# A change to a kernel

A Trainium2 kernel in raw Bass. Each change is traced through the code before it is run; then its result is given, and at the end why.

## The inputs

From the reference program:

~~~python
kernel_name = 'mk_dlrm_tower_d1_rec_r8_61b547'
~~~

The reference program's inputs, by name, type and shape:

~~~text
dense_ctx: float32 [2048, 16]
ids: int32 [2048, 40]
tbl_0: float32 [12500, 32]
tbl_1: float32 [1000, 32]
tbl_2: float32 [12500, 32]
tbl_3: float32 [12500, 32]
tbl_4: float32 [12500, 32]
tbl_5: float32 [1000, 32]
tbl_6: float32 [1000, 32]
tbl_7: float32 [1250, 32]
tbl_8: float32 [12500, 32]
tbl_9: float32 [12500, 32]
tbl_10: float32 [125000, 32]
tbl_11: float32 [12500, 32]
tbl_12: float32 [125000, 32]
tbl_13: float32 [12500, 32]
tbl_14: float32 [12500, 32]
tbl_15: float32 [1250, 32]
tbl_16: float32 [125000, 32]
tbl_17: float32 [12500, 32]
tbl_18: float32 [1250, 32]
tbl_19: float32 [12500, 32]
tbl_20: float32 [12500, 32]
tbl_21: float32 [125000, 32]
tbl_22: float32 [1250, 32]
tbl_23: float32 [1250, 32]
tbl_24: float32 [125000, 32]
tbl_25: float32 [1250, 32]
tbl_26: float32 [1250, 32]
tbl_27: float32 [1000, 32]
tbl_28: float32 [125000, 32]
tbl_29: float32 [12500, 32]
tbl_30: float32 [1000, 32]
tbl_31: float32 [1250, 32]
tbl_32: float32 [1000, 32]
tbl_33: float32 [12500, 32]
tbl_34: float32 [1250, 32]
tbl_35: float32 [1250, 32]
tbl_36: float32 [12500, 32]
tbl_37: float32 [1250, 32]
tbl_38: float32 [1000, 32]
tbl_39: float32 [12500, 32]
W_top1: float32 [796, 512]
b_top1: float32 [512]
W_top2: float32 [512, 256]
b_top2: float32 [256]
W_top3: float32 [256, 1]
L0_rec_W: float32 [780, 32, 32]
~~~

## The kernel

This version passes the check below.

~~~python
from contextlib import ExitStack
import numpy as np
import concourse.bass as bass
from concourse import mybir
F32 = mybir.dt.float32
F32R = mybir.dt.float32r
I32 = mybir.dt.int32
ALU = mybir.AluOpType
ACT = mybir.ActivationFunctionType
P = 128
FIELDS = 40
E = 32
PER = P // E
GROUPS = FIELDS // PER
NB = 256
TILES = NB // P
HALF = 2
QUADS = 4
UNITS = []
for _c in range(GROUPS):
    _n = PER * (_c + 1) - (1 if _c else 0)
    UNITS += [(_c, list(range(_s, min(_s + 4, _n)))) for _s in range(0, _n, 4)]
NU = len(UNITS)
UNIT_END = [sum(1 for c, _ in UNITS if c <= g) for g in range(GROUPS)]
BATCHES = (NU + 1) // 2
Z_SLOTS = E // PER
Z_BANKS = -(-BATCHES // Z_SLOTS)
ROW_SLOTS = 5
assert NU % 2 == 1 and GROUPS % 2 == 0 and GROUPS % ROW_SLOTS == 0 and Z_BANKS % 2 == 0
LEAD = 5
W_TILES = sum(PER * (c + 1) for c in range(GROUPS))
DENSE_AT = 16
def tile_of(c, i):
    return PER * c * (c + 1) // 2 + i
def steps_of(last):
    steps, pending = [], []
    def red(b):
        steps.extend(pending)
        pending.clear()
        steps.append(("red", b))
        if b % Z_SLOTS == Z_SLOTS - 1 or b == BATCHES - 1:
            pending.append(("layer1", b // Z_SLOTS))
    n = 0
    for c in range(GROUPS):
        count = UNIT_END[c] - n
        for at in range(count):
            if at == max(0, count - LEAD) and not (last and c == GROUPS - 1):
                steps.append(("turn", c + 1))
            steps.append(("gen", n))
            if n >= 3 and n % 2:
                red((n - 3) // 2)
            n += 1
    red(BATCHES - 2)
    red(BATCHES - 1)
    return steps + pending + [("layer2", 0), ("layer3", 0)]
def tower_kernel(nc, ids, tables, w_lay, w1_lay, b1, w2, b2, w3, dense_t, ident_in, select_in, out):
    batch = ids.shape[0]
    chunks = batch // NB
    H1, H2 = w2.shape
    M1, M2 = H1 // P, H2 // P
    KB = 2 * Z_BANKS
    PIECE = 10 * P
    pieces = W_TILES * P // PIECE
    GATHER = 16 * PER * TILES
    STACK = 16 * PER * QUADS
    MISC = 2 * GROUPS + M2 + 1
    ids_v = ids.rearrange("(k t p) f -> k p t f", t=TILES, p=P)
    out_v = out.rearrange("(k b) o -> k o b", b=NB)
    dense_v = dense_t.rearrange("d (k b) -> k d b", b=NB)
    with ExitStack() as ctx:
        def sb(name, shape, dt=F32):
            return ctx.enter_context(nc.sbuf_tensor(name, shape, dt))
        def ps(name, shape):
            return ctx.enter_context(nc.psum_tensor(name, shape, F32))
        def sem(name):
            return ctx.enter_context(nc.semaphore(name))
        w_stack = sb("w_stack", [P, W_TILES * P], F32R)
        v_stack = sb("v_stack", [P, FIELDS, NB], F32R)
        idx = sb("idx", [P, TILES, FIELDS], I32)
        rows = sb("rows", [P, ROW_SLOTS, TILES, P])
        e_t = sb("e_t", [P, 2, NB])
        parts = sb("parts", [P, 2, 2, NB], F32R)
        prod = sb("prod", [P, 3, 4 * NB])
        w1_sb = sb("w1_sb", [P, KB, H1])
        w2_sb = sb("w2_sb", [P, M1, H2])
        w3_sb = sb("w3_sb", [P, M2])
        b1_sb = sb("b1_sb", [P, M1])
        b2_sb = sb("b2_sb", [P, M2])
        ident = sb("ident", [P, P])
        select = sb("select", [P, Z_SLOTS, E])
        y_sb = sb("y_sb", [1, NB])
        late = sb("late", [P, 2 * PIECE])
        z_sb = late[:, 0:4 * NB].rearrange("p (s b) -> p s b", s=2)
        h1_sb = late[:, 4 * NB:(4 + M1) * NB].rearrange("p (m b) -> p m b", m=M1)
        h2_sb = late[:, (4 + M1) * NB:(4 + M1 + M2) * NB].rearrange("p (m b) -> p m b", m=M2)
        t_ps = ps("t_ps", [P, 2, 4 * NB])
        z_ps = ps("z_ps", [P, HALF * NB])
        h1_ps = ps("h1_ps", [P, M1, NB])
        misc_ps = ps("misc_ps", [P, 2 * NB])
        w_loaded = [sem(f"w_loaded{b}") for b in range(2)]
        w_rounded = sem("w_rounded")
        w_split = sem("w_split")
        consts = sem("consts")
        idx_loaded = [sem(f"idx_loaded{c}") for c in range(GROUPS)]
        gathered = [sem(f"gathered{c}") for c in range(GROUPS)]
        group_begun = sem("group_begun")
        turned = sem("turned")
        misc_read = sem("misc_read")
        split_done = sem("split_done")
        stacked = [sem(f"stacked{c}") for c in range(GROUPS)]
        gen_done = sem("gen_done")
        mult_done = sem("mult_done")
        red_done = sem("red_done")
        z_read = sem("z_read")
        dense_loaded = sem("dense_loaded")
        layer1_done = sem("layer1_done")
        h1_ready = sem("h1_ready")
        layer2_done = sem("layer2_done")
        layer3_done = sem("layer3_done")
        stored = sem("stored")
        CONSTS = 16 * 7
        block = ctx.enter_context(nc.Block())
        def per_chunk(eng, body):
            with eng.Fori(0, chunks - 1) as k:
                body(k, False)
            body(chunks - 1, True)
        @block.sync
        def _(sp):
            for c in range(GROUPS):
                fs = slice(PER * c, PER * c + PER)
                sp.dma_start(idx[:, :, fs], ids_v[0, :, :, fs]).then_inc(idx_loaded[c], 16)
            with sp.Fori(0, pieces // 2) as n:
                for b in range(2):
                    sp.wait_ge(w_split, 2 * n + b - 1 if b else 2 * n)
                    for q in range(QUADS):
                        sp.dma_start(late[E * q:E * q + E, b * PIECE:(b + 1) * PIECE],
                                     w_lay[:, bass.ds((2 * n + b) * PIECE, PIECE)]).then_inc(w_loaded[b], 16)
            def body(k, last):
                for c in range(GROUPS):
                    if c == 0:
                        sp.wait_ge(gen_done, k * NU)
                    sp.wait_ge(split_done, k * GROUPS + c + 1)
                    for a in range(PER):
                        for q in range(QUADS):
                            sp.dma_start(v_stack[E * q:E * q + E, PER * c + a, :].bitcast(F32),
                                         parts[E * a:E * a + E, c % 2, q % 2, :].bitcast(F32)).then_inc(stacked[c], 16)
                    if not last:
                        sp.wait_ge(gathered[c], (k + 1) * GATHER)
                        fs = slice(PER * c, PER * c + PER)
                        sp.dma_start(idx[:, :, fs], ids_v[k + 1, :, :, fs]).then_inc(idx_loaded[c], 16)
            per_chunk(sp, body)
        @block.gpsimd
        def _(pool):
            def body(k, first):
                for c in range(GROUPS):
                    pool.wait_ge(idx_loaded[c], (k + 1) * 16)
                    if not first or c >= ROW_SLOTS:
                        pool.wait_ge(turned, k * GROUPS + c + 1 - ROW_SLOTS)
                    pool.sem_inc(group_begun, 1)
                    for f in range(PER * c, PER * c + PER):
                        for t in range(TILES):
                            pool.indirect_dma_start(
                                out=rows[:, c % ROW_SLOTS, t, E * (f % PER):E * (f % PER) + E], out_offset=None,
                                in_=tables[f],
                                in_offset=bass.IndirectOffsetOnAxis(ap=idx[:, t, f:f + 1], axis=0),
                            ).then_inc(gathered[c], 16)
            body(0, True)
            with pool.Fori(1, chunks) as k:
                body(k, False)
        @block.scalar
        def _(act):
            act.dma_start(ident[:, :], ident_in).then_inc(consts, 16)
            act.dma_start(select[:, :, :], select_in).then_inc(consts, 16)
            act.dma_start(b1_sb[:, :], b1).then_inc(consts, 16)
            act.dma_start(b2_sb[:, :], b2).then_inc(consts, 16)
            act.dma_start(w3_sb[:, :], w3).then_inc(consts, 16)
            act.dma_start(w2_sb[:, :, :], w2.rearrange("(m p) n -> p m n", p=P)).then_inc(consts, 16)
            act.dma_start(w1_sb[:, :, :], w1_lay).then_inc(consts, 16)
            with act.Fori(0, pieces // 2) as n:
                for b in range(2):
                    act.wait_ge(w_loaded[b], (n + 1) * 16 * QUADS)
                    nc.scalar.copy(w_stack[:, bass.ds((2 * n + b) * PIECE, PIECE)],
                                   late[:, b * PIECE:(b + 1) * PIECE]).then_inc(w_rounded, 1)
            act.wait_ge(consts, CONSTS)
            def turn(k, c):
                at = c % GROUPS
                act.wait_ge(turned, k * GROUPS + c + 1)
                if c >= 2:
                    act.wait_ge(stacked[c - 2], (k + 1) * STACK)
                elif c == 1:
                    act.wait_ge(stacked[GROUPS - 1], k * STACK)
                if c >= 1:
                    act.wait_ge(mult_done, k * NU + (UNIT_END[c - 2] if c >= 2 else 0))
                nc.scalar.copy(parts[:, at % 2, 0, :], misc_ps[:, 0:NB]).then_inc(misc_read, 1)
                nc.scalar.copy(e_t[:, at % 2, :], misc_ps[:, 0:NB]).then_inc(misc_read, 1)
            def body(k, last):
                short = 2 if last else 0
                for kind, n in steps_of(last):
                    if kind == "turn":
                        turn(k, n)
                    elif kind == "red" and (n % Z_SLOTS == Z_SLOTS - 1 or n == BATCHES - 1):
                        zb = n // Z_SLOTS
                        act.wait_ge(red_done, k * NU + min(2 * n + 2, NU))
                        act.wait_ge(layer1_done, k * Z_BANKS + max(0, zb - 1))
                        if zb == 0:
                            act.wait_ge(w_split, pieces)
                        nc.scalar.copy(z_sb[:, zb % 2, :], z_ps[:, :]).then_inc(z_read, 1)
                        if zb == Z_BANKS - 1:
                            act.wait_ge(z_read, k * Z_BANKS + zb + 1)
                            act.dma_start(z_sb[DENSE_AT:DENSE_AT + dense_t.shape[0], zb % 2, NB:2 * NB],
                                          dense_v[k]).then_inc(dense_loaded, 16)
                    elif kind == "layer2":
                        act.wait_ge(layer1_done, (k + 1) * Z_BANKS)
                        for m in range(M1):
                            nc.scalar.activation(h1_sb[:, m, :], h1_ps[:, m, :], ACT.Relu,
                                                 bias=b1_sb[:, m:m + 1]).then_inc(h1_ready, 1)
                        act.wait_ge(layer2_done, k + 1)
                        for m in range(M2):
                            nc.scalar.activation(h2_sb[:, m, :], misc_ps[:, m * NB:(m + 1) * NB], ACT.Relu,
                                                 bias=b2_sb[:, m:m + 1]).then_inc(misc_read, 1)
                    elif kind == "layer3":
                        act.wait_ge(layer3_done, k + 1)
                        act.wait_ge(stored, k * 16)
                        nc.scalar.copy(y_sb[:, :], misc_ps[0:1, 0:NB]).then_inc(misc_read, 1)
                        act.wait_ge(misc_read, (k + 1) * MISC + 2 - short)
                        act.dma_start(out_v[k], y_sb[:, :]).then_inc(stored, 16)
            turn(0, 0)
            per_chunk(act, body)
            act.wait_ge(stored, chunks * 16)
        @block.vector
        def _(dve):
            with dve.Fori(0, pieces // 2) as n:
                for b in range(2):
                    dve.wait_ge(w_rounded, 2 * n + b + 1)
                    w_low = w_stack[P // 2:P, bass.ds((2 * n + b) * PIECE, PIECE)]
                    nc.vector.tensor_tensor(w_low, late[P // 2:P, b * PIECE:(b + 1) * PIECE],
                                            w_low.bitcast(F32), ALU.subtract).then_inc(w_split, 1)
            def lower_part(k, c):
                at = c % GROUPS
                dve.wait_ge(misc_read, k * MISC + 2 * c + 2)
                nc.vector.tensor_tensor(parts[:, at % 2, 1, :], e_t[:, at % 2, :],
                                        parts[:, at % 2, 0, :].bitcast(F32), ALU.subtract).then_inc(split_done, 1)
            def body(k, last):
                due = None
                for kind, n in steps_of(last):
                    if kind == "turn":
                        due = n
                    elif kind == "gen":
                        c, fields = UNITS[n]
                        cols = len(fields) * NB
                        dve.wait_ge(gen_done, k * NU + n + 1)
                        dve.wait_ge(red_done, k * NU + max(0, n - 2))
                        nc.vector.tensor_tensor(
                            prod[:, n % 3, 0:cols].rearrange("p (i b) -> p i b", b=NB),
                            t_ps[:, n % 2, 0:cols].rearrange("p (i b) -> p i b", b=NB),
                            e_t[:, c % 2, :].unsqueeze(1).broadcast_to([P, len(fields), NB]),
                            ALU.mult).then_inc(mult_done, 1)
                        if due is not None:
                            lower_part(k, due)
                            due = None
            lower_part(0, 0)
            per_chunk(dve, body)
        @block.tensor
        def _(pe):
            pe.wait_ge(consts, CONSTS)
            def turn(k, c):
                at = c % GROUPS
                pe.wait_ge(gathered[at], (k + (2 if c == GROUPS else 1)) * GATHER)
                if c >= 1:
                    pe.wait_ge(misc_read, k * MISC + 2 * c)
                for t in range(TILES):
                    mm = nc.tensor.transpose(misc_ps[:, t * P:(t + 1) * P], rows[:, at % ROW_SLOTS, t, :], ident[:, :])
                mm.then_inc(turned, 1)
            def body(k, last):
                short = 2 if last else 0
                for kind, n in steps_of(last):
                    if kind == "turn":
                        turn(k, n)
                    elif kind == "gen":
                        c, fields = UNITS[n]
                        if n == 0 or UNITS[n - 1][0] != c:
                            pe.wait_ge(stacked[c], (k + 1) * STACK)
                        pe.wait_ge(mult_done, k * NU + max(0, n - 1))
                        for a, i in enumerate(fields):
                            at = tile_of(c, i) * P
                            mm = nc.tensor.matmul(t_ps[:, n % 2, a * NB:(a + 1) * NB], w_stack[:, at:at + P],
                                                  v_stack[:, i, :], start=True, stop=True)
                        mm.then_inc(gen_done, 1)
                    elif kind == "red":
                        zb = n // Z_SLOTS
                        if n % Z_SLOTS == 0:
                            pe.wait_ge(z_read, k * Z_BANKS + zb)
                        units = range(2 * n, min(2 * n + 2, NU))
                        pe.wait_ge(mult_done, k * NU + units[-1] + 1)
                        for q in range(2 * len(units)):
                            u = units[q // 2]
                            cols = min(HALF * NB, len(UNITS[u][1]) * NB - (q % 2) * HALF * NB)
                            at = (q % 2) * HALF * NB
                            closes = n % Z_SLOTS == Z_SLOTS - 1 or n == BATCHES - (1 if q < 2 else 2)
                            mm = nc.tensor.matmul(z_ps[E * q:E * q + E, 0:cols], select[:, n % Z_SLOTS, :],
                                                  prod[:, u % 3, at:at + cols],
                                                  start=(n % Z_SLOTS == 0), stop=closes)
                            if q % 2:
                                mm.then_inc(red_done, 1)
                    elif kind == "layer1":
                        zb = n
                        pe.wait_ge(z_read, k * Z_BANKS + zb + 1)
                        for half in range(2):
                            kb = 2 * zb + half
                            if kb == KB - 1:
                                pe.wait_ge(dense_loaded, (k + 1) * 16)
                            for m in range(M1):
                                mm = nc.tensor.matmul(h1_ps[:, m, :], w1_sb[:, kb, m * P:(m + 1) * P],
                                                      z_sb[:, zb % 2, half * NB:(half + 1) * NB],
                                                      start=(kb == 0 and m % 2 == 0), stop=(kb == KB - 1),
                                                      skip_group_check=True)
                        mm.then_inc(layer1_done, 1)
                    elif kind == "layer2":
                        pe.wait_ge(misc_read, k * MISC + 2 * GROUPS + 2 - short)
                        pe.wait_ge(h1_ready, (k + 1) * M1)
                        for m in range(M2):
                            for j in range(M1):
                                mm = nc.tensor.matmul(misc_ps[:, m * NB:(m + 1) * NB],
                                                      w2_sb[:, j, m * P:(m + 1) * P], h1_sb[:, j, :],
                                                      start=(j == 0), stop=(j == M1 - 1))
                        mm.then_inc(layer2_done, 1)
                    elif kind == "layer3":
                        pe.wait_ge(misc_read, k * MISC + 2 * GROUPS + 2 - short + M2)
                        for j in range(M2):
                            mm = nc.tensor.matmul(misc_ps[0:1, 0:NB], w3_sb[:, j:j + 1], h2_sb[:, j, :],
                                                  start=(j == 0), stop=(j == M2 - 1))
                        mm.then_inc(layer3_done, 1)
            turn(0, 0)
            pe.wait_ge(w_split, pieces)
            per_chunk(pe, body)
def kernel(**inputs):
    import concourse.bacc as bacc
    from concourse.bass_utils import run_bass_kernel_spmd
    nc = bacc.Bacc("TRN2", target_bir_lowering=False, num_devices=1)
    arrays = {}
    def give(name, a):
        a = np.ascontiguousarray(a)
        arrays[name] = a
        return nc.dram_tensor(name, a.shape, mybir.dt.from_np(a.dtype), kind="ExternalInput").ap()
    def pair(i, j):
        return i * FIELDS - i * (i + 1) // 2 + j - i - 1
    def columns(name):
        return np.asarray(inputs[name]).reshape(-1, P).T
    w = np.asarray(inputs["L0_rec_W"])
    w_lay = np.zeros((E, W_TILES, PER, E), w.dtype)
    w_top1 = np.asarray(inputs["W_top1"])
    w1_lay = np.zeros((P, 2 * Z_BANKS, w_top1.shape[1]), w_top1.dtype)
    for n, (c, fields) in enumerate(UNITS):
        for a, i in enumerate(fields):
            batch, q = n // 2, 2 * (n % 2) + a // HALF
            for jj in range(PER):
                j = PER * c + jj
                if j > i:
                    w_lay[:, tile_of(c, i), jj, :] = w[pair(i, j)]
                    row = E * q + PER * (batch % Z_SLOTS) + jj
                    w1_lay[row, 2 * (batch // Z_SLOTS) + a % HALF] = w_top1[pair(i, j)]
    pairs = w.shape[0]
    w1_lay[DENSE_AT:DENSE_AT + w_top1.shape[0] - pairs, -1] = w_top1[pairs:]
    select = np.zeros((P, Z_SLOTS, E), np.float32)
    for s in range(Z_SLOTS):
        for p in range(P):
            select[p, s, PER * s + p // E] = 1.0
    ids = give("ids", inputs["ids"])
    tables = [give(f"tbl_{f}", inputs[f"tbl_{f}"]) for f in range(FIELDS)]
    args = [
        give("w_lay", w_lay.reshape(E, -1)), give("w1_lay", w1_lay), give("b1_lay", columns("b_top1")),
        give("W_top2", inputs["W_top2"]), give("b2_lay", columns("b_top2")), give("w3_lay", columns("W_top3")),
        give("dense_t", np.asarray(inputs["dense_ctx"]).T), give("ident_lay", np.eye(P, dtype=np.float32)),
        give("select_lay", select),
    ]
    batch = inputs["ids"].shape[0]
    out = nc.dram_tensor("y", (batch, 1), F32, kind="ExternalOutput").ap()
    tower_kernel(nc, ids, tables, *args, out)
    r = run_bass_kernel_spmd(nc, [arrays], core_ids=[0])
    return r.results[0]["y"]
~~~

## The check

Each version is built for the chip and then run in the instruction-level simulator with its race detector on. The run must end, and the outputs must be finite and agree with the reference within bounds. A version can fail by a data race, a semaphore race, a deadlock, NaN or inf, wrong values, a read of memory that it has not written, or a refusal by the build. The simulator fills memory that was never written with NaN and refuses most reads of bytes that still belong to an earlier tile.

## Change 1, to the kernel above

~~~diff
--- before.py
+++ after.py
@@ -26,33 +26,45 @@
 Z_SLOTS = E // PER
 Z_BANKS = -(-BATCHES // Z_SLOTS)
 ROW_SLOTS = 5
+UNIT_START = [0] + UNIT_END[:-1]
+LEAD = 8
+AHEAD = sum(1 for u in UNIT_START if u < LEAD)
+E_SLOTS = 5
+H2_TILES = 2
+TAIL = [("layer1", Z_BANKS - 1), ("layer2", 0), ("layer3", 0)]
+TAIL_AT = [2, 4, 6]
+assert AHEAD < E_SLOTS and GROUPS % E_SLOTS == 0
 assert NU % 2 == 1 and GROUPS % 2 == 0 and GROUPS % ROW_SLOTS == 0 and Z_BANKS % 2 == 0
-LEAD = 5
 W_TILES = sum(PER * (c + 1) for c in range(GROUPS))
 DENSE_AT = 16
 def tile_of(c, i):
     return PER * c * (c + 1) // 2 + i
-def steps_of(last):
+def steps_of(first, last):
+    turns = {}
+    for g in range(AHEAD, GROUPS + (0 if last else AHEAD)):
+        start = UNIT_START[g] if g < GROUPS else NU + UNIT_START[g - GROUPS]
+        turns.setdefault(start - LEAD, []).append(("turn", g))
+    tails = {} if first else dict(zip(TAIL_AT, TAIL))
     steps, pending = [], []
     def red(b):
         steps.extend(pending)
         pending.clear()
         steps.append(("red", b))
-        if b % Z_SLOTS == Z_SLOTS - 1 or b == BATCHES - 1:
+        if b % Z_SLOTS == Z_SLOTS - 1 and b != BATCHES - 1:
             pending.append(("layer1", b // Z_SLOTS))
-    n = 0
-    for c in range(GROUPS):
-        count = UNIT_END[c] - n
-        for at in range(count):
-            if at == max(0, count - LEAD) and not (last and c == GROUPS - 1):
-                steps.append(("turn", c + 1))
-            steps.append(("gen", n))
-            if n >= 3 and n % 2:
-                red((n - 3) // 2)
-            n += 1
+    for n in range(NU):
+        steps += turns.get(n, [])
+        steps.append(("gen", n))
+        if n >= 3 and n % 2:
+            red((n - 3) // 2)
+        if n in tails:
+            steps.append(tails[n])
     red(BATCHES - 2)
     red(BATCHES - 1)
-    return steps + pending + [("layer2", 0), ("layer3", 0)]
+    return steps
+def misc_reads(steps, until):
+    each = {"turn": 2, "layer2": H2_TILES, "layer3": 1}
+    return sum(each.get(kind, 0) for kind, _ in steps[:steps.index(until)])
 def tower_kernel(nc, ids, tables, w_lay, w1_lay, b1, w2, b2, w3, dense_t, ident_in, select_in, out):
     batch = ids.shape[0]
     chunks = batch // NB
@@ -62,8 +74,11 @@
     PIECE = 10 * P
     pieces = W_TILES * P // PIECE
     GATHER = 16 * PER * TILES
-    STACK = 16 * PER * QUADS
+    STACK = 16 * QUADS
     MISC = 2 * GROUPS + M2 + 1
+    assert M2 == H2_TILES
+    spread = nc.dram_tensor("spread", [GROUPS, P, 2, NB], F32, kind="Internal").ap()
+    spread_v = spread.rearrange("s (a e) h b -> s e a h b", e=E)
     ids_v = ids.rearrange("(k t p) f -> k p t f", t=TILES, p=P)
     out_v = out.rearrange("(k b) o -> k o b", b=NB)
     dense_v = dense_t.rearrange("d (k b) -> k d b", b=NB)
@@ -75,10 +90,10 @@
         def sem(name):
             return ctx.enter_context(nc.semaphore(name))
         w_stack = sb("w_stack", [P, W_TILES * P], F32R)
-        v_stack = sb("v_stack", [P, FIELDS, NB], F32R)
+        v_stack = sb("v_stack", [P, FIELDS - 1, NB], F32R)
         idx = sb("idx", [P, TILES, FIELDS], I32)
         rows = sb("rows", [P, ROW_SLOTS, TILES, P])
-        e_t = sb("e_t", [P, 2, NB])
+        e_t = sb("e_t", [P, E_SLOTS, NB])
         parts = sb("parts", [P, 2, 2, NB], F32R)
         prod = sb("prod", [P, 3, 4 * NB])
         w1_sb = sb("w1_sb", [P, KB, H1])
@@ -88,10 +103,10 @@
         b2_sb = sb("b2_sb", [P, M2])
         ident = sb("ident", [P, P])
         select = sb("select", [P, Z_SLOTS, E])
-        y_sb = sb("y_sb", [1, NB])
         late = sb("late", [P, 2 * PIECE])
         z_sb = late[:, 0:4 * NB].rearrange("p (s b) -> p s b", s=2)
         h1_sb = late[:, 4 * NB:(4 + M1) * NB].rearrange("p (m b) -> p m b", m=M1)
+        y_sb = h1_sb[0:1, 0, :]
         h2_sb = late[:, (4 + M1) * NB:(4 + M1 + M2) * NB].rearrange("p (m b) -> p m b", m=M2)
         t_ps = ps("t_ps", [P, 2, 4 * NB])
         z_ps = ps("z_ps", [P, HALF * NB])
@@ -107,6 +122,8 @@
         turned = sem("turned")
         misc_read = sem("misc_read")
         split_done = sem("split_done")
+        spread_out = sem("spread_out")
+        loads_begun = sem("loads_begun")
         stacked = [sem(f"stacked{c}") for c in range(GROUPS)]
         gen_done = sem("gen_done")
         mult_done = sem("mult_done")
@@ -121,33 +138,55 @@
         CONSTS = 16 * 7
         block = ctx.enter_context(nc.Block())
         def per_chunk(eng, body):
-            with eng.Fori(0, chunks - 1) as k:
-                body(k, False)
-            body(chunks - 1, True)
+            body(0, steps_of(True, False))
+            with eng.Fori(1, chunks - 1) as k:
+                body(k, steps_of(False, False))
+            body(chunks - 1, steps_of(False, True))
+        def misc_start(k):
+            return 2 * AHEAD if isinstance(k, int) and k == 0 else k * MISC + 2 * AHEAD - M2 - 1
+        def after(eng, semaphore, count):
+            if not (isinstance(count, int) and count <= 0):
+                eng.wait_ge(semaphore, count)
         @block.sync
         def _(sp):
             for c in range(GROUPS):
                 fs = slice(PER * c, PER * c + PER)
                 sp.dma_start(idx[:, :, fs], ids_v[0, :, :, fs]).then_inc(idx_loaded[c], 16)
-            with sp.Fori(0, pieces // 2) as n:
+            def load_pieces(n):
                 for b in range(2):
-                    sp.wait_ge(w_split, 2 * n + b - 1 if b else 2 * n)
+                    after(sp, w_split, 2 * n + b - 1)
                     for q in range(QUADS):
                         sp.dma_start(late[E * q:E * q + E, b * PIECE:(b + 1) * PIECE],
                                      w_lay[:, bass.ds((2 * n + b) * PIECE, PIECE)]).then_inc(w_loaded[b], 16)
-            def body(k, last):
-                for c in range(GROUPS):
-                    if c == 0:
-                        sp.wait_ge(gen_done, k * NU)
-                    sp.wait_ge(split_done, k * GROUPS + c + 1)
-                    for a in range(PER):
-                        for q in range(QUADS):
-                            sp.dma_start(v_stack[E * q:E * q + E, PER * c + a, :].bitcast(F32),
-                                         parts[E * a:E * a + E, c % 2, q % 2, :].bitcast(F32)).then_inc(stacked[c], 16)
-                    if not last:
-                        sp.wait_ge(gathered[c], (k + 1) * GATHER)
-                        fs = slice(PER * c, PER * c + PER)
-                        sp.dma_start(idx[:, :, fs], ids_v[k + 1, :, :, fs]).then_inc(idx_loaded[c], 16)
+            load_pieces(0)
+            with sp.Fori(1, pieces // 2) as n:
+                load_pieces(n)
+            def store(k, g):
+                sp.wait_ge(split_done, k * GROUPS + g + 1)
+                sp.dma_start(spread[g % GROUPS], parts[:, g % 2, :, :].bitcast(F32)).then_inc(spread_out, 16)
+            def load(k, c, last):
+                sp.wait_ge(spread_out, (k * GROUPS + c + 1) * 16)
+                used = min(PER, FIELDS - 1 - PER * c)
+                for q in range(QUADS):
+                    sp.dma_start(v_stack[E * q:E * q + E, PER * c:PER * c + used, :].bitcast(F32),
+                                 spread_v[c, :, 0:used, q % 2, :]).then_inc(stacked[c], 16)
+                if not last:
+                    sp.wait_ge(gathered[c], (k + 1) * GATHER)
+                    fs = slice(PER * c, PER * c + PER)
+                    sp.dma_start(idx[:, :, fs], ids_v[k + 1, :, :, fs]).then_inc(idx_loaded[c], 16)
+            def body(k, steps):
+                last = ("turn", GROUPS) not in steps
+                after(sp, gen_done, k * NU)
+                sp.sem_inc(loads_begun, 1)
+                for c in range(AHEAD):
+                    load(k, c, last)
+                for kind, g in steps:
+                    if kind == "turn":
+                        store(k, g)
+                        if g < GROUPS:
+                            load(k, g, last)
+            for g in range(AHEAD):
+                store(0, g)
             per_chunk(sp, body)
         @block.gpsimd
         def _(pool):
@@ -182,50 +221,53 @@
                     nc.scalar.copy(w_stack[:, bass.ds((2 * n + b) * PIECE, PIECE)],
                                    late[:, b * PIECE:(b + 1) * PIECE]).then_inc(w_rounded, 1)
             act.wait_ge(consts, CONSTS)
-            def turn(k, c):
-                at = c % GROUPS
-                act.wait_ge(turned, k * GROUPS + c + 1)
-                if c >= 2:
-                    act.wait_ge(stacked[c - 2], (k + 1) * STACK)
-                elif c == 1:
-                    act.wait_ge(stacked[GROUPS - 1], k * STACK)
-                if c >= 1:
-                    act.wait_ge(mult_done, k * NU + (UNIT_END[c - 2] if c >= 2 else 0))
-                nc.scalar.copy(parts[:, at % 2, 0, :], misc_ps[:, 0:NB]).then_inc(misc_read, 1)
-                nc.scalar.copy(e_t[:, at % 2, :], misc_ps[:, 0:NB]).then_inc(misc_read, 1)
-            def body(k, last):
-                short = 2 if last else 0
-                for kind, n in steps_of(last):
+            def turn(k, g):
+                act.wait_ge(turned, k * GROUPS + g + 1)
+                after(act, spread_out, (k * GROUPS + g - 1) * 16)
+                before = g - E_SLOTS
+                after(act, mult_done, k * NU + (UNIT_END[before] if before >= 0 else 0))
+                nc.scalar.copy(parts[:, g % 2, 0, :], misc_ps[:, 0:NB]).then_inc(misc_read, 1)
+                nc.scalar.copy(e_t[:, g % E_SLOTS, :], misc_ps[:, 0:NB]).then_inc(misc_read, 1)
+            def tail(k, step, reads):
+                if step[0] == "layer1":
+                    act.wait_ge(layer1_done, (k + 1) * Z_BANKS)
+                    after(act, stored, k * 16)
+                    for m in range(M1):
+                        nc.scalar.activation(h1_sb[:, m, :], h1_ps[:, m, :], ACT.Relu,
+                                             bias=b1_sb[:, m:m + 1]).then_inc(h1_ready, 1)
+                elif step[0] == "layer2":
+                    act.wait_ge(layer2_done, k + 1)
+                    for m in range(M2):
+                        nc.scalar.activation(h2_sb[:, m, :], misc_ps[:, m * NB:(m + 1) * NB], ACT.Relu,
+                                             bias=b2_sb[:, m:m + 1]).then_inc(misc_read, 1)
+                else:
+                    act.wait_ge(layer3_done, k + 1)
+                    nc.scalar.copy(y_sb[:, :], misc_ps[0:1, 0:NB]).then_inc(misc_read, 1)
+                    act.wait_ge(misc_read, reads + 1)
+                    act.dma_start(out_v[k], y_sb[:, :]).then_inc(stored, 16)
+            def body(k, steps):
+                for step in steps:
+                    kind, n = step
                     if kind == "turn":
                         turn(k, n)
                     elif kind == "red" and (n % Z_SLOTS == Z_SLOTS - 1 or n == BATCHES - 1):
                         zb = n // Z_SLOTS
                         act.wait_ge(red_done, k * NU + min(2 * n + 2, NU))
-                        act.wait_ge(layer1_done, k * Z_BANKS + max(0, zb - 1))
-                        if zb == 0:
+                        after(act, layer1_done, k * Z_BANKS + max(0, zb - 1))
+                        if isinstance(k, int) and k == 0 and zb == 0:
                             act.wait_ge(w_split, pieces)
                         nc.scalar.copy(z_sb[:, zb % 2, :], z_ps[:, :]).then_inc(z_read, 1)
                         if zb == Z_BANKS - 1:
                             act.wait_ge(z_read, k * Z_BANKS + zb + 1)
                             act.dma_start(z_sb[DENSE_AT:DENSE_AT + dense_t.shape[0], zb % 2, NB:2 * NB],
                                           dense_v[k]).then_inc(dense_loaded, 16)
-                    elif kind == "layer2":
-                        act.wait_ge(layer1_done, (k + 1) * Z_BANKS)
-                        for m in range(M1):
-                            nc.scalar.activation(h1_sb[:, m, :], h1_ps[:, m, :], ACT.Relu,
-                                                 bias=b1_sb[:, m:m + 1]).then_inc(h1_ready, 1)
-                        act.wait_ge(layer2_done, k + 1)
-                        for m in range(M2):
-                            nc.scalar.activation(h2_sb[:, m, :], misc_ps[:, m * NB:(m + 1) * NB], ACT.Relu,
-                                                 bias=b2_sb[:, m:m + 1]).then_inc(misc_read, 1)
-                    elif kind == "layer3":
-                        act.wait_ge(layer3_done, k + 1)
-                        act.wait_ge(stored, k * 16)
-                        nc.scalar.copy(y_sb[:, :], misc_ps[0:1, 0:NB]).then_inc(misc_read, 1)
-                        act.wait_ge(misc_read, (k + 1) * MISC + 2 - short)
-                        act.dma_start(out_v[k], y_sb[:, :]).then_inc(stored, 16)
-            turn(0, 0)
+                    elif step in TAIL:
+                        tail(k - 1, step, misc_start(k) + misc_reads(steps, step))
+            for g in range(AHEAD):
+                turn(0, g)
             per_chunk(act, body)
+            for step in TAIL:
+                tail(chunks - 1, step, misc_start(chunks) - 2 * AHEAD + misc_reads(TAIL, step))
             act.wait_ge(stored, chunks * 16)
         @block.vector
         def _(dve):
@@ -235,52 +277,81 @@
                     w_low = w_stack[P // 2:P, bass.ds((2 * n + b) * PIECE, PIECE)]
                     nc.vector.tensor_tensor(w_low, late[P // 2:P, b * PIECE:(b + 1) * PIECE],
                                             w_low.bitcast(F32), ALU.subtract).then_inc(w_split, 1)
-            def lower_part(k, c):
-                at = c % GROUPS
-                dve.wait_ge(misc_read, k * MISC + 2 * c + 2)
-                nc.vector.tensor_tensor(parts[:, at % 2, 1, :], e_t[:, at % 2, :],
-                                        parts[:, at % 2, 0, :].bitcast(F32), ALU.subtract).then_inc(split_done, 1)
-            def body(k, last):
-                due = None
-                for kind, n in steps_of(last):
+            def lower_part(k, g, reads):
+                dve.wait_ge(misc_read, reads + 2)
+                nc.vector.tensor_tensor(parts[:, g % 2, 1, :], e_t[:, g % E_SLOTS, :],
+                                        parts[:, g % 2, 0, :].bitcast(F32), ALU.subtract).then_inc(split_done, 1)
+            def body(k, steps):
+                due = []
+                for step in steps:
+                    kind, n = step
                     if kind == "turn":
-                        due = n
+                        due.append(step)
                     elif kind == "gen":
                         c, fields = UNITS[n]
                         cols = len(fields) * NB
                         dve.wait_ge(gen_done, k * NU + n + 1)
-                        dve.wait_ge(red_done, k * NU + max(0, n - 2))
+                        after(dve, red_done, k * NU + max(0, n - 2))
                         nc.vector.tensor_tensor(
                             prod[:, n % 3, 0:cols].rearrange("p (i b) -> p i b", b=NB),
                             t_ps[:, n % 2, 0:cols].rearrange("p (i b) -> p i b", b=NB),
-                            e_t[:, c % 2, :].unsqueeze(1).broadcast_to([P, len(fields), NB]),
+                            e_t[:, c % E_SLOTS, :].unsqueeze(1).broadcast_to([P, len(fields), NB]),
                             ALU.mult).then_inc(mult_done, 1)
-                        if due is not None:
-                            lower_part(k, due)
-                            due = None
-            lower_part(0, 0)
+                        for turn in due:
+                            lower_part(k, turn[1], misc_start(k) + misc_reads(steps, turn))
+                        due.clear()
+            for g in range(AHEAD):
+                lower_part(0, g, 2 * g)
             per_chunk(dve, body)
         @block.tensor
         def _(pe):
             pe.wait_ge(consts, CONSTS)
-            def turn(k, c):
-                at = c % GROUPS
-                pe.wait_ge(gathered[at], (k + (2 if c == GROUPS else 1)) * GATHER)
-                if c >= 1:
-                    pe.wait_ge(misc_read, k * MISC + 2 * c)
+            def turn(k, g, reads):
+                pe.wait_ge(gathered[g % GROUPS], (k + 1 + g // GROUPS) * GATHER)
+                after(pe, misc_read, reads)
                 for t in range(TILES):
-                    mm = nc.tensor.transpose(misc_ps[:, t * P:(t + 1) * P], rows[:, at % ROW_SLOTS, t, :], ident[:, :])
+                    mm = nc.tensor.transpose(misc_ps[:, t * P:(t + 1) * P], rows[:, g % ROW_SLOTS, t, :], ident[:, :])
                 mm.then_inc(turned, 1)
-            def body(k, last):
-                short = 2 if last else 0
-                for kind, n in steps_of(last):
+            def layer1(k, zb):
+                pe.wait_ge(z_read, k * Z_BANKS + zb + 1)
+                for half in range(2):
+                    kb = 2 * zb + half
+                    if kb == KB - 1:
+                        pe.wait_ge(dense_loaded, (k + 1) * 16)
+                    for m in range(M1):
+                        mm = nc.tensor.matmul(h1_ps[:, m, :], w1_sb[:, kb, m * P:(m + 1) * P],
+                                              z_sb[:, zb % 2, half * NB:(half + 1) * NB],
+                                              start=(kb == 0 and m % 2 == 0), stop=(kb == KB - 1),
+                                              skip_group_check=True)
+                mm.then_inc(layer1_done, 1)
+            def tail(k, step, reads):
+                if step[0] == "layer1":
+                    layer1(k, step[1])
+                elif step[0] == "layer2":
+                    pe.wait_ge(misc_read, reads)
+                    pe.wait_ge(h1_ready, (k + 1) * M1)
+                    for m in range(M2):
+                        for j in range(M1):
+                            mm = nc.tensor.matmul(misc_ps[:, m * NB:(m + 1) * NB],
+                                                  w2_sb[:, j, m * P:(m + 1) * P], h1_sb[:, j, :],
+                                                  start=(j == 0), stop=(j == M1 - 1))
+                    mm.then_inc(layer2_done, 1)
+                else:
+                    pe.wait_ge(misc_read, reads)
+                    for j in range(M2):
+                        mm = nc.tensor.matmul(misc_ps[0:1, 0:NB], w3_sb[:, j:j + 1], h2_sb[:, j, :],
+                                              start=(j == 0), stop=(j == M2 - 1))
+                    mm.then_inc(layer3_done, 1)
+            def body(k, steps):
+                for step in steps:
+                    kind, n = step
                     if kind == "turn":
-                        turn(k, n)
+                        turn(k, n, misc_start(k) + misc_reads(steps, step))
                     elif kind == "gen":
                         c, fields = UNITS[n]
                         if n == 0 or UNITS[n - 1][0] != c:
                             pe.wait_ge(stacked[c], (k + 1) * STACK)
-                        pe.wait_ge(mult_done, k * NU + max(0, n - 1))
+                        after(pe, mult_done, k * NU + max(0, n - 1))
                         for a, i in enumerate(fields):
                             at = tile_of(c, i) * P
                             mm = nc.tensor.matmul(t_ps[:, n % 2, a * NB:(a + 1) * NB], w_stack[:, at:at + P],
@@ -289,7 +360,7 @@
                     elif kind == "red":
                         zb = n // Z_SLOTS
                         if n % Z_SLOTS == 0:
-                            pe.wait_ge(z_read, k * Z_BANKS + zb)
+                            after(pe, z_read, k * Z_BANKS + zb)
                         units = range(2 * n, min(2 * n + 2, NU))
                         pe.wait_ge(mult_done, k * NU + units[-1] + 1)
                         for q in range(2 * len(units)):
@@ -302,37 +373,16 @@
                                                   start=(n % Z_SLOTS == 0), stop=closes)
                             if q % 2:
                                 mm.then_inc(red_done, 1)
-                    elif kind == "layer1":
-                        zb = n
-                        pe.wait_ge(z_read, k * Z_BANKS + zb + 1)
-                        for half in range(2):
-                            kb = 2 * zb + half
-                            if kb == KB - 1:
-                                pe.wait_ge(dense_loaded, (k + 1) * 16)
-                            for m in range(M1):
-                                mm = nc.tensor.matmul(h1_ps[:, m, :], w1_sb[:, kb, m * P:(m + 1) * P],
-                                                      z_sb[:, zb % 2, half * NB:(half + 1) * NB],
-                                                      start=(kb == 0 and m % 2 == 0), stop=(kb == KB - 1),
-                                                      skip_group_check=True)
-                        mm.then_inc(layer1_done, 1)
-                    elif kind == "layer2":
-                        pe.wait_ge(misc_read, k * MISC + 2 * GROUPS + 2 - short)
-                        pe.wait_ge(h1_ready, (k + 1) * M1)
-                        for m in range(M2):
-                            for j in range(M1):
-                                mm = nc.tensor.matmul(misc_ps[:, m * NB:(m + 1) * NB],
-                                                      w2_sb[:, j, m * P:(m + 1) * P], h1_sb[:, j, :],
-                                                      start=(j == 0), stop=(j == M1 - 1))
-                        mm.then_inc(layer2_done, 1)
-                    elif kind == "layer3":
-                        pe.wait_ge(misc_read, k * MISC + 2 * GROUPS + 2 - short + M2)
-                        for j in range(M2):
-                            mm = nc.tensor.matmul(misc_ps[0:1, 0:NB], w3_sb[:, j:j + 1], h2_sb[:, j, :],
-                                                  start=(j == 0), stop=(j == M2 - 1))
-                        mm.then_inc(layer3_done, 1)
-            turn(0, 0)
+                    elif step in TAIL:
+                        tail(k - 1, step, misc_start(k) + misc_reads(steps, step))
+                    else:
+                        layer1(k, n)
+            for g in range(AHEAD):
+                turn(0, g, 2 * g)
             pe.wait_ge(w_split, pieces)
             per_chunk(pe, body)
+            for step in TAIL:
+                tail(chunks - 1, step, misc_start(chunks) - 2 * AHEAD + misc_reads(TAIL, step))
 def kernel(**inputs):
     import concourse.bacc as bacc
     from concourse.bass_utils import run_bass_kernel_spmd
~~~

### Trace

1. Hunks in order.
- Constants: `LEAD = 8`, `E_SLOTS = 5`, `TAIL`, and `steps_of(first, last)` with `misc_reads`.
- `STACK = 16 * QUADS`; new DRAM tensor `spread` [10,128,2,256].
- `v_stack` loses one field, `e_t` grows to 5 slots, and `y_sb` becomes a row of `h1_sb`.
- Semaphores `spread_out` and `loads_begun`; helpers `misc_start` and `after`; first chunk peeled.
- SP: looser `w_split` wait; `store`/`load` through DRAM instead of SBUF-to-SBUF copies.
- ACT, DVE, PE: `AHEAD` turns primed; layer1(last)/2/3 move into the next chunk's steps or to the end.

2. Numbers. GROUPS=10. Units per group are 1,2,...,10, so NU=55 and UNIT_START=0,1,3,6,10,15,21,28,36,45. Starts below 8 give AHEAD=4. BATCHES=28, Z_SLOTS=8, Z_BANKS=4. Turns 4..9 stand before gens 2,7,13,20,28,37; turns 10..13 before gens 47,48,50,53. Tails come after gens 2,4,6. Reds 7,15,23 leave layer1 0,1,2 pending, and each is emitted by the next red. Red 27 leaves none, since `b != BATCHES - 1`; layer1 3 is in `TAIL`. No step is lost.

3. Does the `misc_read` arithmetic hold? With M2=2, MISC=23. Priming gives 8 reads, and chunk 0 has ten turns, so 28. `misc_start(1)` = 23+8-3 = 28. A middle chunk adds 20+3=23. The last chunk adds 12+3, reaching 23*chunks-3, and the final tail uses 23*chunks+5-8. Equal. In one middle chunk turn 4 contributes 2, layer2 2, layer3 1, then turn 5: the `misc_ps` users alternate PE and ACT in one step order, each PE use with its `misc_read` wait. Consistent.

4. The `w_split` wait. For n=1, b=0 it is 1: piece 0 was the previous user of buffer 0, and one increment proves it finished. For b=1 it is 2, proving piece 1. For n=0 `after` drops both. The looser count still covers the reused half.

5. Space, per partition, taking M1=4 (four h1 and two h2 tiles beside 1024 columns of z fill `late` exactly): 112640 w_stack + 39936 v_stack + 320 + 5120 rows + 5120 e_t + 4096 parts + 12288 prod + 16384 w1 + 4096 w2 + 32 small vectors + 512 + 1024 + 10240 late = 211808. The Trainium skill's SBUF page gives about 208 KiB usable, 212992. It fits, 1024 bytes above before.

6. `v_stack` with 39 fields: group 9 has units over 0..38, and `used = min(4, 39-36)` = 3. Source `spread_v[c, :, 0:used, q % 2, :]` is [32, used, 256], matching the destination; `q % 2` picks high or low as before. In bounds.

7. `e_t` reuse: turn g writes slot g%5 after `UNIT_END[g-5]` multiplies. Turn 4 waits k*55, covering group 9 of the chunk before, also slot 4. Turn 10 waits 21 within the chunk, group 5's end. Lower parts run on DVE ahead of those multiplies. Ordered.

8. `y_sb` over `h1_sb`: the copy follows `layer3_done`, after layer2 read `h1_sb`. The next ReLU waits `after(act, stored, k * 16)`. The store itself waits `misc_read` reads+1. Closed. `h1_ps` is restarted by layer1 0 after red 7, long after PE's layer2 waited `h1_ready`.

9. `z_sb`: zb=1 of chunk k waits `layer1_done` k*4, so the deferred layer1 3 has read slot 1. The first write over `late` keeps `w_split >= pieces` in the peeled chunk. Closed.

10. Deadlock? SP's body waits `gen_done` k*55, which PE reaches without later SP work; then loads 0..3 release gens 0..9 and turn 4. ACT turn 4 needs mult 55k and store 2, both earlier. Gather k+1 of group 0 needs `idx_loaded[0]`, issued in load 0, and `turned` 10k+6; turn 10 then finds it. No cycle appears.

11. `spread` reuse: slot 0 is rewritten by store 10 after split 10, which follows DVE gens that PE ran only after `stacked[0]`. Closed on the data side, provided `spread_out` waits mean what they count.

12. Do they? All stores do `.then_inc(spread_out, 16)`. Priming: `for g in range(AHEAD): store(0, g)`, each waiting only `split_done` g+1, with nothing waiting on the previous store. ACT turn 0 waits -16 and turn 1 waits 0, both dropped by `after`. So splits 0 and 1 can both happen, and stores 0 and 1 can both be in flight, with no completion wait between.

13. ACT turn 2 then waits `spread_out >= 16` before rewriting `parts[:, 0, 0, :]`, which store 0 reads. Could store 1 supply those counts? The Trainium skill's DMA page says each participating engine posts its own +1 and that completion is not FIFO per issuing engine; two in-flight DMAs sharing one semaphore let an intermediate wait pass early. Both come from SP, but being on one queue does not make the first 16 increments store 0's. Store 1's increments can therefore meet the 16 meant for store 0.

14. Is it closed elsewhere? Turn 3 waits 32 with stores 0, 1 and perhaps 2 issued. `load(0, 0)` waits 16 after four stores were issued, though `split_done >= 4` already implies ACT saw 32; `load(0, 2)` waits 48 with stores 2 and 3 possibly in flight together. In the middle steps `store(k, g)` is followed by `load(k, g)`, whose wait serialises the stores. For g=10..13 there is no load, so the overlap recurs in each non-last chunk. The old code gave each group its own `stacked[c]` and waited for the full count, so it had no such partial wait.

15. Consequence beyond the count: an early pass would let ACT overwrite `parts` under store 0, or let load 2 read `spread` before store 2 lands. That is a data race behind the ambiguous wait.

16. Weighing: layout, counts, space and tail order close. The one open place is `spread_out`, shared by overlapping stores and waited at intermediate multiples of 16. A detector that asks which increments can meet a wait should meet it first at ACT's turn 2 in priming. If the checker treats one queue's DMAs as completing in order, the version would pass. The forecast is a semaphore race.

Verdict before the run: it fails with a semaphore race (chance of passing: 32 in 100).

### Result

The version failed with a semaphore race.

~~~text
SemaphoreRace: Activation (I-1078) waits for semaphore $129 spread_out >= 16, which can be met by SP (I-102) (incremented it to 16) and also by SP (I-104) (incremented it to 32): on hardware the wait may pass after either.
~~~

## Trying a fix

Steps 12 to 14 found it: Activation's `spread_out >= 16` at turn 2 can be met by both SP stores, I-102 and I-104. A semaphore per `parts` half is enough, because turn g already waits for store g-2; that keeps stores to different halves overlapping.

~~~diff
--- before.py
+++ after.py
@@ -123,5 +123,5 @@
         misc_read = sem("misc_read")
         split_done = sem("split_done")
-        spread_out = sem("spread_out")
+        spread_out = [sem(f"spread_out{b}") for b in range(2)]
         loads_begun = sem("loads_begun")
         stacked = [sem(f"stacked{c}") for c in range(GROUPS)]
@@ -164,7 +164,7 @@
             def store(k, g):
                 sp.wait_ge(split_done, k * GROUPS + g + 1)
-                sp.dma_start(spread[g % GROUPS], parts[:, g % 2, :, :].bitcast(F32)).then_inc(spread_out, 16)
+                sp.dma_start(spread[g % GROUPS], parts[:, g % 2, :, :].bitcast(F32)).then_inc(spread_out[g % 2], 16)
             def load(k, c, last):
-                sp.wait_ge(spread_out, (k * GROUPS + c + 1) * 16)
+                sp.wait_ge(spread_out[c % 2], (k * (GROUPS // 2) + c // 2 + 1) * 16)
                 used = min(PER, FIELDS - 1 - PER * c)
                 for q in range(QUADS):
@@ -224,5 +224,5 @@
             def turn(k, g):
                 act.wait_ge(turned, k * GROUPS + g + 1)
-                after(act, spread_out, (k * GROUPS + g - 1) * 16)
+                after(act, spread_out[g % 2], (k * (GROUPS // 2) + g // 2) * 16)
                 before = g - E_SLOTS
                 after(act, mult_done, k * NU + (UNIT_END[before] if before >= 0 else 0))
~~~

Each parity gets five stores per chunk, so store g is number 5k + g//2 + 1, and turn g waits for 5k + g//2. Store g follows split g, which follows that wait, so increments on one semaphore are ordered, including those that loads 0 to 3 wait for. One more semaphore is used. The remaining risk is a second fault in the deferred tail or the reuse of `spread`; the counts recounted there close, which favours a pass. Chance of passing: 86 in 100.

The patched version passed the check.

The pass confirms that one semaphore per `parts` half clears the reported wait, and that no second fault the check can see lay behind it; the patched version was not run on a chip. The patch cures the fault: turn g waits for the full count of every earlier store of its parity. It costs one more semaphore, and stores to different halves may still overlap. The four edits were tested only together.

## Why change 1 failed

The deciding rule is on the Trainium skill's DMA page: each participating engine posts its own +1, and completion is not FIFO per issuing engine. When two DMAs in flight share a semaphore, a wait for part of their total can pass early.

Before the change, each group had its own `stacked[c]`, and Activation waited for the full count of its copies.

On a chip, Activation could overwrite `parts[:, 0, 0, :]` while store 0 still reads it.

The trace in hindsight. Steps 12 and 13 decided it, and both hold. The further overlaps of step 14, `load(0, 2)` at 48 and groups 10 to 13 with no load, were not reported; by the printed lines the parity semaphores make those waits sound too. The result settles step 16's doubt about a checker that takes one queue's DMAs as completing in order: it does not. The space sum in step 5 recounts to 211808, though it rests on M1=4, which was inferred. The patched version keeps the layout, tail order and `misc_read` counts of the other steps, and its pass is consistent with them.

To carry over. When separate per-group DMA semaphores are merged into one running count, find each wait for a partial count and check every increment that it does not count. Such an increment is safe when it is ordered after the wait, or after the increments that the wait counted; it can race when it is ordered after neither. Look first at priming loops, where guards drop the early waits.
